# A change to a kernel

A Trainium2 kernel in raw Bass. Each change is traced through the code before it is run; then its result is given, and at the end why.

## The inputs

From the reference program:

~~~python
kernel_name = 'mk_decoder_postln_d1_seqx_r4_b64eb7'
~~~

The reference program's inputs, by name, type and shape:

~~~text
x: float32 [16, 256, 256]
ctx_1024: float32 [16, 256, 256]
L0_attn_w_qkv: float32 [768, 256]
L0_attn_w_out: float32 [256, 256]
L0_xattn_wq_w: float32 [256, 256]
L0_xattn_wq_b: float32 [256]
L0_xattn_wk_w: float32 [256, 256]
L0_xattn_wk_b: float32 [256]
L0_xattn_wv_w: float32 [256, 256]
L0_xattn_wv_b: float32 [256]
L0_ffn_router_prob: float32 [4, 512, 4]
L0_ffn_norm_w: float32 [256]
L0_ffn_norm_b: float32 [256]
L0_ffn_q_w: float32 [256, 256]
L0_ffn_q_b: float32 [256]
L0_ffn_k_w: float32 [256, 256]
L0_ffn_k_b: float32 [256]
L0_ffn_v_w: float32 [256, 256]
L0_ffn_v_b: float32 [256]
L0_ffn_o_w: float32 [256, 256]
L0_ffn_o_b: float32 [256]
~~~

## The kernel

This version passes the check below. Parts that the changes do not touch are left out, as marked.

~~~python
from contextlib import ExitStack
import concourse.bass as bass
from concourse import mybir
F32 = mybir.dt.float32
BF16 = mybir.dt.bfloat16
ALU = mybir.AluOpType
ACT = mybir.ActivationFunctionType
AX = mybir.AxisListType
NB, S, D = 16, 256, 256
P = 128
H1, D1 = 16, D // 16
H3, D3 = 8, D // 8
PREFIX = 16
EPS = 1e-5
NEG = -1.0e30
STACK_ROWS = (((0, 3, 1), (3, 5, 1), (5, 6, 1)), ((1, 6, 2), (2, 5, 2), (0, 1, 1)))
MROW = 96
NESTED = ((128, 0, 0, 128), (64, 0, 128, 192), (32, 0, 192, 256), (128, 1, 0, 64))
NESTED_OUT = ((0, 128, 0, 0, 128), (0, 64, 0, 128, 256), (0, 64, 1, 0, 64), (64, 128, 1, 0, 32))
Q3_USED = (256, 192, 128, 128, 64, 64, 64, 64)
ROWS3 = 4
T3_COLS = tuple(Q3_USED[u] + Q3_USED[ROWS3 + u] for u in range(ROWS3))
def rows3(u):
    return slice(D3 * u, D3 * u + D3)
def place3(h):
    m, u = h // ROWS3, h % ROWS3
    return u, (0 if m == 0 else Q3_USED[u])
LAG = {"P": 0, "A": 1, "B": 2, "C1": 2, "C": 3}
CONST_COLS = {}
# ... lines 30 to 34 left out
CONST_W = _at
def build(nc, xT, x, ctxT, consts, w1_qkvT, w1_oT, w2_q, w2_k, w2_vT, b2, bv2, w3_qT, w3_kT, w3_vT,
          w3_oT, b3, bv3, bo3, out):
    with ExitStack() as ctx:
        def sb(name, shape, dt=F32):
            return ctx.enter_context(nc.sbuf_tensor(name, shape, dt))
        def psum(name, shape):
            return ctx.enter_context(nc.psum_tensor(name, shape, F32))
        def sem(name):
            return ctx.enter_context(nc.semaphore(name))
        stacks1_dram = nc.dram_tensor("stacks1_dram", [2, 6, D, S], BF16, kind="Internal").ap()
# ... lines 46 to 56 left out
        CST = sb("CST", [P, CONST_W])
        ident = CST[:, CONST_COLS["ident"][0]:CONST_COLS["ident"][1]]
        identb = sb("identb", [P, P], BF16)
        MASKS = {"mask_q0": ("causal",) * 4, "mask_k0": ("bandT",) * 2}
# ... lines 61 to 65 left out
        XT = sb("XT", [P, 2, S])
        XR = sb("XR", [P, 2, D])
# ... lines 68 to 73 left out
        nmaxp1 = sb("nmaxp1", [P, 2, 32], BF16)
# ... lines 75 to 81 left out
        CT = sb("CT", [P, 2, S])
        X1T, QK2 = sb("X1T", [P, 2, S]), sb("QK2", [P, 2, S])
        V2 = sb("V2", [P, 2, D])
# ... lines 85 to 91 left out
        XN = sb("XN", [P, 2, S])
# ... lines 93 to 114 left out
        xT_in, x_in, ctxT_in = sem("xT_in"), sem("x_in"), sem("ctxT_in")
# ... lines 116 to 118 left out
        proj1, scores1, mrows1, scoresT1, pv1, attn1 = (
            sem(n) for n in ("proj1", "scores1", "mrows1", "scoresT1", "pv1", "attn1"))
        proj2, attn2 = sem("proj2"), sem("attn2")
# ... lines 122 to 125 left out
        v1_ready, v2_ready, xn_ready = sem("v1_ready"), sem("v2_ready"), sem("xn_ready")
# ... lines 127 to 133 left out
        evac1, max1, msplit1, mcopy1, norm1, ln1 = (
            sem(n) for n in ("evac1", "max1", "msplit1", "mcopy1", "norm1", "ln1"))
        rec2, max2, ln2, rows2 = sem("rec2"), sem("max2"), sem("ln2"), sem("rows2")
        rowsums2 = sem("rowsums2")
# ... lines 138 to 143 left out
        FILLS = {"A2_0": ("r1", "A", max1, N_SC1, N_SC1 - 1), "A2_1": ("r0", "A", max1, N_SC1, N_SC1),
                 "C1v": ("m1", "C", v3_plain, 1, 1),
                 "V2": ("m1", "B", v2_ready, 1, 1),
                 "X1T": ("m0", "B", act2, N_ACT2, 1), "QK2": ("m0", "B", act2, N_ACT2, 3),
                 "Pq": ("a0", "P", evac1, N_EV1, 1), "S2": ("m0", "B", act2, N_ACT2, 5),
                 "C2_0": ("r0", "C", max3, N_SC3, N_SC3), "C2_1": ("r1", "C", max3, N_SC3, N_SC3),
                 "Pk": ("a1", "P", evac1, N_EV1, 2), "PT2": ("m0", "B", pT2, 1, 1),
                 "Y2": ("m0", "B", ln2, N_LN2, 2), "mT1": ("r0", "A", mcopy1, 2, 1),
                 "mT3": ("r1", "C", mcopy3, 1, 1), "Pv": ("m1", "P", v1_ready, 1, 1),
                 "C3_0": ("r0", "C", exp3, N_T3, N_T3), "C3_1": ("r1", "C", exp3, N_T3, N_T3),
# ... lines 154 to 156 left out
        BANKS = {"m0": misc[:, 0, :], "m1": misc[:, 1, :], "r0": row_ps[:, 0, :], "r1": row_ps[:, 1, :],
                 "a0": acc[:, 0].rearrange("p i q -> p (i q)"), "a1": acc[:, 1].rearrange("p i q -> p (i q)"),
                 "c0": col_ps[:, 0, :], "c1": col_ps[:, 1, :]}
        ROW_BANKS3 = ("r0", "r1", "c0", "c1")
        COL_BANKS3 = ("c0", "c1", "r0", "r1")
        COL_BANKS1 = ("c0", "c1", "r1")
        def bank_of(fill):
            return BANKS[FILLS[fill][0]]
        def fixed(t):
            return type(t) is int
        def on(stage, t):
            return not fixed(t) or 0 <= t - LAG[stage] < NB
        def draining(t):
            return fixed(t) and t - LAG["A"] >= NB
        def first_Z(t):
            return fixed(t) and t == LAG["B"]
        def early(t):
            return fixed(t) and t == 1
        def wait(eng, s, n):
            if not fixed(n) or n > 0:
                eng.wait_ge(s, n)
        def bank_free(pe, t, fill):
            order = list(FILLS)
            n = order.index(fill)
            same = [m for m in range(len(order)) if FILLS[order[m]][0] == FILLS[fill][0]]
            if not fixed(t):
                m = same[same.index(n) - 1]
                _, stage, s, per, after = FILLS[order[m]]
                pe.wait_ge(s, (t - LAG[stage] - (0 if m < n else 1)) * per + after)
                return
            for m in same:
                _, stage, s, per, after = FILLS[order[m]]
                seq = min(t - LAG[stage] - (0 if m < n else 1), NB - 1)
                if seq >= 0:
                    pe.wait_ge(s, seq * per + after)
        def steps(eng, run):
            for t in range(4):
                run(t, t % 2)
            with eng.Fori(4, NB - 3, 2) as t:
                run(t, 0)
                run(t + 1, 1)
            for t in range(NB - 2, NB + LAG["C"]):
                run(t, t % 2)
        def wait_weights(eng, t):
            if fixed(t) and t == 1:
                eng.wait_ge(weights_in, 16 * 6)
            if fixed(t) and t == 2:
                eng.wait_ge(weights3_in, 16 * 10)
        block = ctx.enter_context(nc.Block())
        @block.sync
        def _(sp):
            n = 0
            def load(dst, src, landed):
                sp.dma_start(dst, src).then_inc(landed, 16)
            def load_weights(pairs, landed):
                for dst, src in pairs:
                    load(dst[:], src.rearrange("(k p) o -> p k o", p=P), landed)
# ... lines 214 to 221 left out
            def load_weights3():
                load_weights(((W3q, w3_qT), (W3k, w3_kT), (W3v, w3_vT), (W3o, w3_oT)), weights3_in)
                load(B3[:], b3, weights3_in)
                load(B3v[:], bv3.partition_broadcast(P), weights3_in)
                sp.wait_ge(pool_ready, 8)
                for r0, r1, tile, f0, f1 in NESTED_OUT:
                    load(B3o[r0:r1, tile, f0:f1], bo3[f0:f1].partition_broadcast(r1 - r0), weights3_in)
            def run(t, odd):
                p, a, c = (t - LAG[x] for x in ("P", "A", "C"))
                def count(n):
                    return n if fixed(n) else sp.snap(n)
                def bounce_out(i, part, ready, n, wrote):
                    first, end, step = STACK_ROWS[i][part]
                    copies = len(range(first, end, step))
                    sp.wait_ge(ready, n)
                    sp.dma_start(stacks1_dram[i, first:end:step].rearrange("s (p m) t -> p s (m t)", p=P),
                                 parts1[:, i, part:part + 1, :, :].rearrange("p s m t -> p s (m t)")
                                 .broadcast_to([P, copies, 2 * S])).then_inc(wrote, 16)
                def stack(dst, i, wrote):
                    sp.wait_ge(wrote, count(48 * p + 48))
                    sp.dma_start(dst[0:MROW].rearrange("p h t -> p (h t)"), stacks1_dram[i].rearrange(
                        "s (d h) t -> (s d) (h t)", d=D1)).then_inc(stacks1_in, 16)
                def next_input():
                    if on("A", t):
                        wait(sp, proj2, count(4 * a))
                    sp.wait_ge(proj1, count(3 * p + 3))
                    sp.dma_start(XT[:], xT[:, :, bass.ds(count(p * S + S), S)]).then_inc(xT_in, 16)
                    if on("A", t):
                        sp.dma_start(CT[:], ctxT[:, :, bass.ds(count(a * S), S)]).then_inc(ctxT_in, 16)
                if on("A", t):
                    wait(sp, ln1, count((a - 1) * N_LN1 + 2))
# ... lines 253 to 270 left out
                if fixed(t) and t + 1 >= NB and on("A", t):
                    sp.wait_ge(proj2, 4 * a)
                    sp.dma_start(CT[:], ctxT[:, :, a * S:a * S + S]).then_inc(ctxT_in, 16)
                if fixed(t) and t == 0:
                    load_weights3()
# ... lines 276 to 278 left out
            steps(sp, run)
            sp.wait_ge(out_stored, 16 * NB)
        @block.gpsimd
        def _(pool):
# ... lines 283 to 288 left out
            def select(t, g, block):
                a = t - LAG["A"]
                n = 2 * g + block
                pool.wait_ge(exp1, N_T1 * a + 3 * g + 2 + block)
                nc.gpsimd.tensor_tensor(pool_fence[:, n:n + 1], minus_half[:, 0:1], minus_half[:, 0:1], ALU.add)
                if block == 0:
                    p = PT1[:, g, 0:2, :].rearrange("p f (u w q) -> p (f u) w q", u=2, w=2)[:, :, 0, :]
                else:
                    p = PT1[:, g, 2, :].rearrange("p (u q) -> p u q", u=4)
                nc.gpsimd.affine_select(p, p, [[0, 4], [1, P]], ALU.is_ge, fill_zero, base=0,
                                        channel_multiplier=-1).then_inc(select1, 1)
            fill_zero = pool.to_reg(0.0)
            def low_part(rest, parts, mid, low, i, n):
                pool.wait_ge(mid, n)
                nc.gpsimd.tensor_tensor(parts[:, i, 2, :, :].rearrange("p m t -> p (m t)"), rest[:, i, :],
                                        parts[:, i, 1, :, :].rearrange("p m t -> p (m t)"),
                                        ALU.subtract).then_inc(low, 1)
            def root(i, ready, n, seq, norms=1):
                pool.wait_ge(ready, n)
                nc.gpsimd.tensor_tensor(rstd[:, i:i + norms, :], vare[:, i:i + norms, :],
                                        minus_half[:, 0:2 * norms].rearrange("p (n q) -> p n q", q=2), ALU.pow)\
                    .then_inc(rstd_ready[i], 1)
                pool.wait_ge(rstd_ready[i], 2 * seq + 1)
                nc.gpsimd.tensor_tensor(shift[:, i:i + norms, :], rstd[:, i:i + norms, :],
                                        nmean[:, i:i + 1, :].broadcast_to([P, norms, 2]), ALU.mult)\
                    .then_inc(rstd_ready[i], 1)
# ... lines 315 to 352 left out
        def _(act):
            def mid_part(rest, parts, evac, n, mid, i):
                act.wait_ge(evac, n)
                nc.scalar.activation(parts[:, i, 1, :, :].rearrange("p m t -> p (m t)"), rest[:, i, :],
                                     ACT.Copy).then_inc(mid, 1)
            def norm_end(i, y, dst, seq, ready, root=None):
                act.wait_ge(rstd_ready[i if root is None else root], 2 * seq + 2)
                for q in range(2):
                    nc.scalar.activation(dst[:, q, :], y[:, q, :], ACT.Identity, bias=shift[:, i, q:q + 1],
                                         scale=rstd[:, i, q:q + 1]).then_inc(ready, 1)
            def biased(dst, fill):
                for m in range(2):
                    nc.scalar.activation(dst[:, m, :], bank_of(fill)[:, m * S:m * S + S],
                                         ACT.Identity, bias=Bqk[:, m:m + 1]).then_inc(act2, 1)
            def high_part(t, i, fill):
                act.wait_ge(proj1, 3 * t + 1 + i)
                wait(act, (q_out1, k_out1)[i], 48 * t)
                nc.scalar.activation(parts1[:, i, 0, :, :].rearrange("p m t -> p (m t)"), bank_of(fill),
                                     ACT.Copy).then_inc(high1, 1)
            def copy_V1(t, odd):
                act.wait_ge(proj1, 3 * t + 3)
                if fixed(t):
                    act.wait_ge(pool_ready, 1)
                wait(act, pv1, 4 * (t - LAG["A"]))
                nc.scalar.activation(V1[:, odd].rearrange("p k h e -> p (k h) e")[:, :, 0:D1],
                                     bank_of("Pv").rearrange("p (m d) -> p m d", d=D1),
                                     ACT.Copy).then_inc(v1_ready, 1)
            def run(t, odd):
                wait_weights(act, t)
                b = t - LAG["B"]
                if on("C", t):
                    norm_end(1, Y2, X2x2, t - LAG["C"], x2_ready)
                if on("C", t):
                    act.wait_ge(proj3, 4 * (t - LAG["C"]) + 4)
                    wait(act, v3_ready, t - LAG["C"])
                    nc.scalar.activation(V3_plain[:].rearrange("p m f -> p (m f)"), bank_of("C1v"),
                                         ACT.Copy).then_inc(v3_plain, 1)
                if on("B", t):
                    norm_end(0, Y1, X1, b, x1_ready)
                    act.wait_ge(proj2, 4 * b + 1)
                    nc.scalar.activation(V2[:].rearrange("p m f -> p (m f)"), bank_of("V2"),
                                         ACT.Copy).then_inc(v2_ready, 1)
                    act.wait_ge(proj2, 4 * b + 2)
                    nc.scalar.activation(X1T[:].rearrange("p m t -> p (m t)"), bank_of("X1T"),
                                         ACT.Copy).then_inc(act2, 1)
                    act.wait_ge(rows2, 3 * b + 1)
                    for q in range(2):
                        nc.scalar.activation(unused2[:, q, :], XU2[:, q, :], ACT.Copy, accum_out=rowsum2[:, q:q + 1])\
                            .then_inc(rowsums2, 1)
                    act.wait_ge(proj2, 4 * b + 3)
                    biased(QK2, "QK2")
                if on("P", t):
                    high_part(t, 0, "Pq")
                if on("B", t):
                    act.wait_ge(max2, 4 * b + 4)
                    for q, (lo, hi) in enumerate(((0, 128), (128, 384))):
                        nc.scalar.activation(P2[:].rearrange("p c k -> p (c k)")[:, lo:hi],
                                             bank_of("S2")[:, lo:hi], ACT.Exp,
                                             bias=bias2[:, q:q + 1], scale=1.0 / 16.0,
                                             accum_out=sum2[:, q:q + 1]).then_inc(act2, 1)
                if on("P", t):
                    high_part(t, 1, "Pk")
                if on("B", t):
                    act.wait_ge(attn2, 2 * b + 1)
                    nc.scalar.activation(PT2[:].rearrange("p c k -> p (c k)"), bank_of("PT2")[:, 0:384],
                                         ACT.Copy).then_inc(pT2, 1)
                a, c = t - LAG["A"], t - LAG["C"]
                if on("P", t):
                    mid_part(rest1, parts1, evac1, N_EV1 * t + 1, mid1, 0)
                for k in range(2):
                    if on("C", t):
                        for u in range(2):
                            act.wait_ge(scoresT3, N_T3 * c + 3 * k + u + 1)
                            nc.scalar.activation(PT3[:, k, u, 0:T3_COLS[u]], col_ps[:, u, 0:T3_COLS[u]], ACT.Exp,
                                                 scale=1.0 / 16.0).then_inc(exp3, 1)
                        act.wait_ge(scoresT3, N_T3 * c + 3 * k + 3)
                        nc.scalar.activation(PT3[:, k, 2:4, 0:T3_COLS[2]], row_ps[:, :, 0:T3_COLS[2]], ACT.Exp,
                                             scale=1.0 / 16.0).then_inc(exp3, 1)
# ... lines 431 to 433 left out
                for j in range(N_T1):
                    if on("B", t) and j == (7 if first_Z(t) else 2):
                        norm_end(2, Y2, Z2, b, z2_ready, root=1)
                    if on("A", t):
                        act.wait_ge(scoresT1, N_T1 * a + j + 1)
                        if j == 0:
                            wait(act, pv1, 4 * a)
                        nc.scalar.activation(PT1[:, j // 3, j % 3, :], BANKS[COL_BANKS1[j % 3]], ACT.Exp,
                                             scale=0.25).then_inc(exp1, 1)
                if on("C1", t):
                    c1 = t - LAG["C1"]
                    for i in range(2):
                        act.wait_ge(proj3, 4 * c1 + 2 + i)
                        for m in range(2):
                            nc.scalar.activation((Q3, K3)[i][:, m, :], bank_of(("C1q", "C1k")[i])[:, m * S:m * S + S],
                                                 ACT.Identity, bias=B3[:, 2 + i, m:m + 1]).then_inc(qk3_ready, 1)
                if on("C", t):
                    wait(act, out_stored, 16 * c)
                    norm_end(3, Y3, OUT, c, out_ready)
                if fixed(t) and t == 0:
                    fold2()
            def fold2():
                act.wait_ge(folded2, 1)
                nc.scalar.activation(W2qk[:].rearrange("p m j -> p (m j)"), BANKS["m0"], ACT.Copy)\
                    .then_inc(fold_ready2, 1)
                nc.scalar.activation(Wqbk[:], BANKS["m1"][:, 0:D], ACT.Copy).then_inc(fold_ready2, 1)
                nc.scalar.activation(Bqk[:], BANKS["m1"][:, D:D + 3], ACT.Copy).then_inc(fold_ready2, 1)
            steps(act, run)
        @block.vector
        def _(dve):
# ... lines 464 to 466 left out
            def prepare_constants():
                nc.vector.tensor_copy(bk_wide[:], B2[:, 1, :].unsqueeze(2).broadcast_to([P, 2, P])).then_inc(const_ready, 1)
                nc.vector.tensor_copy(identb[:], ident).then_inc(const_ready, 1)
                for n, blocks in MASKS.items():
                    for i, block_mask in enumerate(blocks):
                        nc.vector.tensor_copy(masks[n][:, i * P:i * P + P], cst(block_mask)).then_inc(const_ready, 1)
                dve.wait_ge(low1, 2)
                for i in range(2):
                    nc.vector.tensor_copy(K1[MROW:P, i, :, :], cst("pick1", MROW, P).unsqueeze(2).broadcast_to([32, H1, S]))\
                        .then_inc(const_ready, 1)
                nc.vector.tensor_copy(pick3[:], cst("pick3").unsqueeze(2).broadcast_to([P, H3, P]))\
                    .then_inc(const_ready, 1)
            def norm_stats(i, y, s):
                for q in range(2):
                    nc.vector.bn_stats(stats[:, i, q, :], y[:, q, :]).then_inc(s, 1)
            def norm_aggregate(i, s, n):
                dve.wait_ge(s, n + 2)
                nc.vector.memset(fence[:, N_SC1 + i:N_SC1 + i + 1], 0.0)
                for q in range(2):
                    nc.vector.bn_aggr(mv[:, i, q, :], stats[:, i, q, :]).then_inc(s, 1)
            def norm_moments(i, s, n):
                dve.wait_ge(s, n + 4)
                nc.vector.tensor_scalar(vare[:, i, :], mv[:, i, :, 1], EPS, None, ALU.add).then_inc(s, 1)
                nc.vector.tensor_scalar(nmean[:, i, :], mv[:, i, :, 0], -1.0, None, ALU.mult).then_inc(s, 1)
            def norm_moments_twice(i, s, n):
                dve.wait_ge(s, n + 4)
                var = mv[:, i, :, 1]
                nc.vector.tensor_scalar(vare[:, i, :], var, EPS, 0.25, ALU.add, ALU.mult).then_inc(s, 1)
                nc.vector.tensor_scalar(vare[:, i + 1, :], var, 1.0 + EPS, EPS * EPS, ALU.mult, ALU.add).then_inc(s, 1)
                nc.vector.tensor_scalar(nmean[:, i, :], mv[:, i, :, 0], -1.0, None, ALU.mult).then_inc(s, 1)
            def norm(i, y, s, base, n):
                norm_stats(i, y, s)
                norm_aggregate(i, s, base + n)
                norm_moments(i, s, base + n)
            def split_max(nmax, nmaxp, heads, maxes, n_max, split, base):
                dve.wait_ge(maxes, n_max)
                nc.vector.tensor_copy(nmaxp[:, :, 0:heads], nmax[:]).then_inc(split, 1)
                dve.wait_ge(split, base + 1)
                nc.vector.tensor_tensor(nmaxp[:, :, heads:2 * heads], nmax[:], nmaxp[:, :, 0:heads],
                                        ALU.subtract).then_inc(split, 1)
            def maxima3_first(c, us):
                for u in us:
                    dve.wait_ge(scores3, N_SC3 * c + u + 1)
                    nc.vector.tensor_reduce(nmax3[:, 0].rearrange("p (m u) -> p m u", m=2)[:, :, u],
                                            BANKS[ROW_BANKS3[u]].rearrange("p (m k) -> p m k", m=2),
                                            AX.X, ALU.max, negate=True).then_inc(max3, 1)
            def maxima3_last(c):
                dve.wait_ge(scores3, N_SC3 * c + N_SC3)
                nc.vector.tensor_reduce(nmax3[:, 1, 0:2], row_ps[:, :, 0:S], AX.X, ALU.max, negate=True)\
                    .then_inc(max3, 1)
            def split_max3(c):
                each = nmax3[:].unsqueeze(2).broadcast_to([P, 2, ROWS3, H3])
                dve.wait_ge(max3, N_SC3 * c + N_SC3)
                nc.vector.tensor_copy(nmaxp3[:, :, :, 0:H3], each).then_inc(msplit3, 1)
                dve.wait_ge(msplit3, 2 * c + 1)
                nc.vector.tensor_tensor(nmaxp3[:, :, :, H3:2 * H3], each, nmaxp3[:, :, :, 0:H3],
                                        ALU.subtract).then_inc(msplit3, 1)
            def copy_max3(c):
                dve.wait_ge(mrows3, c + 1)
                nc.vector.tensor_copy(mrow3[:], bank_of("mT3").bitcast(BF16)[:, 0:S]).then_inc(mcopy3, 1)
            def copy_max(mrow, fill, ready, n, copied):
                dve.wait_ge(ready, n)
                nc.vector.tensor_copy(mrow[MROW:P, :], bank_of(fill)[MROW:P, :].bitcast(BF16)[:, 0:S])\
                    .then_inc(copied, 1)
            def spread_max(mrow, dst, heads, copied, n):
                dve.wait_ge(copied, n)
                nc.vector.tensor_copy(dst, mrow[MROW:P, :].unsqueeze(1).broadcast_to([32, heads, S]))\
                    .then_inc(copied, 1)
            def row_maxima(j, heads, dst, scores, n, done):
                dve.wait_ge(scores, n)
                nc.vector.tensor_reduce(dst, row_ps[:, (j + 1) % 2, :].rearrange("p (h k) -> p h k", h=heads),
                                        AX.X, ALU.max, negate=True).then_inc(done, 1)
            def masked_maxima(j, nmax, scores, n):
                dve.wait_ge(scores, n)
                nc.vector.memset(fence[:, j:j + 1], 0.0)
                for u in range(2):
                    h = 2 * (j - 4) + u
                    last = nc.vector.tensor_tensor_reduce(
                        unused[:, h, :], row_ps[:, (j + 1) % 2, u * S:u * S + S], mask_last[:], -1.0, 3.0e38,
                        ALU.add, ALU.min, nmax[:, 1, h:h + 1])
                last.then_inc(max1, 1)
            def rest1_of(t, i, fill):
                dve.wait_ge(high1, 2 * t + i + 1)
                nc.vector.tensor_tensor(rest1[:, i, :], bank_of(fill), parts1[:, i, 0, :, :].rearrange(
                    "p m t -> p (m t)"), ALU.subtract).then_inc(evac1, 1)
            def divide1(a, half):
# ... lines 553 to 565 left out
            def divide3(c):
                dve.wait_ge(pv3, c + 1)
                for half, n in ((0, 0), (1, 6)):
                    places = [x for x in NESTED if x[1] == half]
                    for rows, k, t0, t1 in places:
                        nc.vector.reciprocal(rsum3[0:rows, k, t0:t1], acc[0:rows, k, 1, t0:t1]).then_inc(norm3, 1)
                    dve.wait_ge(norm3, 8 * c + n + len(places))
                    for rows, k, t0, t1 in places:
                        nc.vector.tensor_tensor(OT3[0:rows, k, t0:t1], acc[0:rows, k, 0, t0:t1],
                                                rsum3[0:rows, k, t0:t1], ALU.mult).then_inc(norm3, 1)
            def norm_XN(c1):
                dve.wait_ge(proj3, 4 * c1 + 1)
                for rows, k, t0, t1 in NESTED:
                    nc.vector.tensor_scalar(XN[0:rows, k, t0:t1], bank_of("Z")[0:rows, k * S + t0:k * S + t1],
                                            B3[0:rows, 0, k:k + 1], B3[0:rows, 1, k:k + 1],
                                            ALU.mult, ALU.add).then_inc(xn_ready, 1)
            def maxima2(b):
                dve.wait_ge(proj2, 4 * b + 4)
                for q, (lo, hi) in enumerate(((0, 128), (128, 384))):
                    nc.vector.tensor_reduce(nmax2[:, q:q + 1], bank_of("S2")[:, lo:hi], AX.X, ALU.max,
                                            negate=True).then_inc(max2, 1)
                dve.wait_ge(max2, 4 * b + 2)
                dve.wait_ge(rows2, 3 * b + 3)
                nc.vector.tensor_tensor(nmaxr2[:], nmax2[:], row2[:], ALU.subtract).then_inc(max2, 1)
                dve.wait_ge(max2, 4 * b + 3)
                nc.vector.scalar_tensor_tensor(out=bias2[:], in0=nmaxr2[:], scalar=1.0 / 16.0, in1=row2_16[:],
                                               op0=ALU.mult, op1=ALU.add).then_inc(max2, 1)
            def run(t, odd):
                wait_weights(dve, t)
                if fixed(t) and t == 1:
                    dve.wait_ge(pool_ready, 8)
                    prepare_constants()
# ... lines 598 to 600 left out
                for j in range(N_SC1):
# ... lines 602 to 605 left out
                    if on("B", t) and j == 0:
                        dve.wait_ge(attn1, b + 1)
                        dve.wait_ge(x_in, 16 * b + 16)
                        for q in range(2):
                            nc.vector.tensor_tensor(Y1[:, q, :], bank_of("A4")[:, q * D:q * D + D], XR[:, q, :],
                                                    ALU.add).then_inc(ln1, 1)
                        dve.wait_ge(ln1, N_LN1 * b + 2)
                        norm_stats(0, Y1, ln1)
                    if on("B", t) and j == 1:
                        norm_aggregate(0, ln1, N_LN1 * b + 2)
                    if on("B", t) and j == 2:
                        norm_moments(0, ln1, N_LN1 * b + 2)
                if on("A", t):
                    split_max(nmax1, nmaxp1, H1, max1, N_SC1 * a + N_SC1, msplit1, 2 * a)
                if on("C", t):
                    maxima3_first(c, (0, 1))
                if on("B", t) and draining(t):
                    maxima2(b)
                if on("C", t):
                    maxima3_first(c, (2, 3))
                if on("B", t) and not draining(t):
                    maxima2(b)
                if on("C", t):
                    maxima3_last(c)
                    split_max3(c)
                if on("P", t) and not early(t):
                    rest1_of(t, 0, "Pq")
                if on("C", t):
                    copy_max3(c)
                if on("A", t):
                    copy_max(mrow1, "mT1", mrows1, a + 1, mcopy1)
                if on("P", t) and not early(t):
                    rest1_of(t, 1, "Pk")
                if on("A", t):
                    spread_max(mrow1, Q1[MROW:P, 1 - odd, :, :], H1, mcopy1, 2 * a + 1)
                if on("B", t):
# ... lines 642 to 648 left out
                    for q in range(2):
                        nc.vector.scalar_tensor_tensor(out=Y2[:, q, :], in0=bank_of("Y2")[:, q * D:q * D + D],
                                                       scalar=rsum2[:, q:q + 1], in1=X1b[:, q, :],
                                                       op0=ALU.mult, op1=ALU.add).then_inc(ln2, 1)
# ... lines 653 to 655 left out
                    norm_moments_twice(1, ln2, N_LN2 * b + 2)
                if on("C1", t) and draining(t):
                    norm_XN(c1)
                if on("C", t):
                    divide3(c)
                if on("C1", t) and not draining(t):
                    norm_XN(c1)
                if on("C", t):
# ... lines 664 to 676 left out
        def _(pe):
            mm = nc.tensor.matmul
            def tokens_by_feature(fill, w, xt, i, cols=S):
                m, k = i // 2, i % 2
                n = S if k == 0 else cols
                return mm(bank_of(fill)[:, m * S:m * S + n], w[:, k, m * P:m * P + P], xt[:, k, 0:n],
                          start=(k == 0), stop=(k == 1), skip_group_check=True)
            def features_by_token(fill, w, xt, q, parts=range(2)):
                for k in parts:
                    last = mm(bank_of(fill)[:, q * D:q * D + D], xt[:, k, q * P:q * P + P], w[:, k, 0:D],
                              start=(k == 0), stop=(k == 1))
                return last
            def turn(fill, src):
                for k in range(2):
                    for q in range(2):
                        last = nc.tensor.transpose(bank_of(fill)[:, k * S + q * P:k * S + q * P + P],
                                                   src[:, q, k * P:k * P + P], ident)
                return last
            def project(t, fill, ready, n, w, xt, i, done):
                if i == 0:
                    pe.wait_ge(ready, n)
                    bank_free(pe, t, fill)
                last = tokens_by_feature(fill, w, xt, i)
                if i == 3:
                    last.then_inc(done, 1)
            def Z(t):
                c = t - LAG["C1"]
                pe.wait_ge(z2_ready, 2 * c + 2)
                bank_free(pe, t, "Z")
                turn("Z", Z2).then_inc(proj3, 1)
            def C1_qk(t, fill, w):
                c = t - LAG["C1"]
                pe.wait_ge(xn_ready, 4 * c + 4)
                bank_free(pe, t, fill)
                for i in range(4):
                    last = tokens_by_feature(fill, w, XN, i, P)
                last.then_inc(proj3, 1)
            def C1_v(t):
                bank_free(pe, t, "C1v")
                bank = bank_of("C1v")
                mm(bank[:, 0:D], XN[:, 0, 0:P], W3v[:, 0, :], start=True, stop=False)
                mm(bank[:, 0:D], XN[:, 1, 0:P], W3v[:, 1, :], start=False, stop=True)
                mm(bank[:, D:2 * D], XN[:, 0, P:S], W3v[:, 0, :], start=True, stop=True).then_inc(proj3, 1)
            def A2_scores(t, j, q1, k1):
# ... lines 721 to 739 left out
                last.then_inc(scores1, 1)
            def keep_busy(n, bank):
                for _ in range(n):
                    mm(BANKS[bank], idle_work[:, 0:P], idle_work[:], start=True, stop=True)
            def C2_first(t):
# ... lines 745 to 748 left out
                if fixed(t):
                    wait(pe, exp1, N_T1 * (min(t - LAG["A"], NB)))
                else:
                    pe.wait_ge(exp1, N_T1 * (t - LAG["A"]))
                for m in range(2):
# ... lines 754 to 758 left out
            def C2_last(t):
                c = t - LAG["C"]
                pe.wait_ge(max3, N_SC3 * c + 2)
                for u in range(2):
                    last = mm(row_ps[:, u, 0:S], Q3[rows3(u), 0, P:S], K3[rows3(u), 0, :], start=True, stop=True)
                last.then_inc(scores3, 1)
            def turn_max(t, stage, fill, split, nmaxp, ready):
                bank_free(pe, t, fill)
                pe.wait_ge(split, 2 * (t - LAG[stage]) + 2)
                rows = bank_of(fill)[MROW:P, :].bitcast(BF16)
                for q in range(2):
                    last = nc.tensor.transpose(rows[:, q * P:q * P + P], nmaxp[:, q, :], identb[:])
                last.then_inc(ready, 1)
            def turn_max3(t):
                bank_free(pe, t, "mT3")
                pe.wait_ge(msplit3, 2 * (t - LAG["C"]) + 2)
                rows = bank_of("mT3").bitcast(BF16)
                for q in range(2):
                    last = nc.tensor.transpose(rows[:, q * P:q * P + P],
                                               nmaxp3[:, q].rearrange("p u e -> p (u e)"), identb[:])
                last.then_inc(mrows3, 1)
            def turn_X1(t):
                pe.wait_ge(x1_ready, 2 * (t - LAG["B"]) + 2)
                bank_free(pe, t, "X1T")
                turn("X1T", X1).then_inc(proj2, 1)
            def S2(t):
                pe.wait_ge(act2, N_ACT2 * (t - LAG["B"]) + 3)
                bank_free(pe, t, "S2")
                bank = bank_of("S2")
                mm(bank[:, 0:P], identb[:], masks["mask_q0"][:, 0:P], start=True, stop=False)
                for k in range(2):
                    mm(bank[:, 0:P], QK2[:, k, 0:P], CT[:, k, 0:P], start=False, stop=(k == 1))
                mm(bank[:, S:S + P], identb[:], masks["mask_q0"][:, 0:P], start=True, stop=False,
                   skip_group_check=True)
                for k in range(2):
                    last = mm(bank[:, P:P + S], QK2[:, k, P:S], CT[:, k, :], start=False, stop=(k == 1),
                              skip_group_check=True)
                last.then_inc(proj2, 1)
            def V2_projection(t, i):
                if i == 0:
                    pe.wait_ge(ctxT_in, 16 * (t - LAG["B"]) + 16)
                    bank_free(pe, t, "V2")
                last = features_by_token("V2", W2v, CT, i // 2, (i % 2,))
                if i == 3:
                    last.then_inc(proj2, 1)
            def turn_P2(t):
                pe.wait_ge(act2, N_ACT2 * (t - LAG["B"]) + 5)
                bank_free(pe, t, "PT2")
                for i in range(3):
                    last = nc.tensor.transpose(bank_of("PT2")[:, i * P:i * P + P], P2[:, i, :], ident)
                last.then_inc(attn2, 1)
            def Y2_product(t):
                b = t - LAG["B"]
                pe.wait_ge(pT2, b + 1)
                pe.wait_ge(v2_ready, b + 1)
                bank_free(pe, t, "Y2")
                bank = bank_of("Y2")
                mm(bank[:, 0:D], PT2[:, 0, :], V2[:, 0, :], start=True, stop=True)
                mm(bank[:, D:2 * D], PT2[:, 1, :], V2[:, 0, :], start=True, stop=False)
                mm(bank[:, D:2 * D], PT2[:, 2, :], V2[:, 1, :], start=False, stop=True).then_inc(attn2, 1)
            def C3_scores(t, k):
                c = t - LAG["C"]
                if k == 0:
                    pe.wait_ge(mcopy3, c + 1)
                    bank_free(pe, t, "C3_0")
                    bank_free(pe, t, "C3_1")
                else:
                    pe.wait_ge(exp3, N_T3 * c + 3)
                keys = slice(k * P, k * P + P)
                heads = [(h, *place3(h)) for h in range(H3)]
                for h, u, col in heads:
                    mm(BANKS[COL_BANKS3[u]][:, col:col + Q3_USED[h]], K3[rows3(u), h // ROWS3, keys],
                       Q3[rows3(u), h // ROWS3, 0:Q3_USED[h]], start=(h < ROWS3), stop=False, skip_group_check=True)
                for h, u, col in heads:
                    last = mm(BANKS[COL_BANKS3[u]][:, col:col + Q3_USED[h]], pick3[rows3(u), h, :],
                              mrow3[rows3(u), 0:Q3_USED[h]], start=False, stop=(h >= ROWS3), skip_group_check=True)
                    if h >= ROWS3 and u != 2:
                        last.then_inc(scoresT3, 1)
            def C3_products(t, k):
                c = t - LAG["C"]
                if k == 0:
                    pe.wait_ge(v3_ready, c + 1)
                    if fixed(t):
                        pe.wait_ge(evac1, N_EV1 * min(t + 1, NB))
                        pe.wait_ge(norm1, N_NORM1 * min(t - LAG["A"], NB))
                        wait(pe, norm3, 8 * c)
                    else:
# ... lines 846 to 886 left out
            def A3_products(t, g, v1):
# ... lines 888 to 891 left out
                if g == 0:
                    pe.wait_ge(v1_ready, a + 1)
                    if fixed(t):
                        wait(pe, norm1, N_NORM1 * a)
                        pe.wait_ge(evac1, N_EV1 * min(t + 1, NB))
                if even and (not fixed(t) or t >= LAG["C"]):
                    pe.wait_ge(norm3, 8 * (t - LAG["C"]) + (6 if g == 0 else 8))
                pe.wait_ge(select1, N_SEL1 * a + 2 * g + 1)
                for u in range(4):
# ... lines 901 to 908 left out
            def P_v(t, i):
                if i == 0:
                    if fixed(t) and t == 0:
                        pe.wait_ge(w1v_in, 16)
                    bank_free(pe, t, "Pv")
                last = features_by_token("Pv", W1[:, :, 2 * D:3 * D], XT, i // 2, (i % 2,))
                if i == 3:
                    last.then_inc(proj1, 1)
            def A4(t, half):
                pe.wait_ge(norm1, N_NORM1 * (t - LAG[("A", "B")[half]]) + (4, 8)[half])
                if half == 0:
                    bank_free(pe, t, "A4")
                for q in range(2):
                    last = mm(bank_of("A4")[:, q * D:q * D + D], OT1[:, half, q * P:q * P + P], W1o[:, half, :],
                              start=(half == 0 and q == 0), stop=(half == 1), skip_group_check=True)
                if half == 1:
                    last.then_inc(attn1, 1)
            def C4(t):
                pe.wait_ge(norm3, 8 * (t - LAG["C"]) + 8)
                bank_free(pe, t, "C4")
                bank = bank_of("C4")
                mm(bank[:, 0:D], OT3[:, 0, 0:P], W3o[:, 0, :], start=True, stop=False)
                mm(bank[:, 0:D], OT3[:, 1, 0:P], W3o[:, 1, :], start=False, stop=True)
                mm(bank[:, D:D + P], OT3[:, 0, P:S], W3o[:, 0, 0:P], start=True, stop=True).then_inc(attn3, 1)
# ... lines 933 to 949 left out
            def run(t, odd):
                b = t - LAG["B"]
                q1, k1, v1 = Q1[:, 1 - odd], K1[:, 1 - odd], V1[:, 1 - odd]
                def Pq(i, first=False):
                    if on("P", t) and early(t) == first:
                        project(t, "Pq", xT_in, 16 * t + 16, W1[:, :, 0:D], XT, i, proj1)
                def Pk(i, first=False):
                    if on("P", t) and early(t) == first:
                        project(t, "Pk", xT_in, 16 * t + 16, W1[:, :, D:2 * D], XT, i, proj1)
                def Pv(i, first=False):
                    if on("P", t) and early(t) == first:
                        P_v(t, i)
                last_one, second_last = fixed(t) and t == NB + LAG["C"] - 1, fixed(t) and t == NB + LAG["C"] - 2
                if early(t):
                    pe.wait_ge(fold_ready2, 3)
                    keep_busy(6, "c1")
                    for projection in (Pq, Pk, Pv):
                        for i in range(4):
# ... lines 968 to 971 left out
                def Q2_(i):
                    if on("B", t):
                        project(t, "QK2", act2, N_ACT2 * b + 1, W2qk, X1T, i, proj2)
                def scores(g, f):
                    if on("A", t):
                        A3_scores(t, g, f, q1, k1)
                def products(g):
                    if on("A", t):
                        A3_products(t, g, v1)
                for j in range(N_SC1):
                    if on("A", t):
                        A2_scores(t, j, q1, k1)
                    if j == 0 and on("B", t):
                        A4(t, 1)
                    if j == 1 and on("C", t) and not last_one:
                        C1_v(t)
                    if j == 2:
                        Pq(0)
                    if 3 <= j <= 6 and on("B", t):
                        V2_projection(t, j - 3)
                    if j == 7 and on("B", t):
                        turn_X1(t)
                    if j in (8, 9):
                        Pq(j - 7)
                    if j == 9:
                        Pq(3)
                    if j >= 10:
                        Q2_(2 * j - 20)
                        Q2_(2 * j - 19)
                Pk(0)
                if on("C", t):
# ... lines 1003 to 1008 left out
                if last_one:
                    pe.wait_ge(ln3, N_LN3 * (NB - 2) + 4)
                    keep_busy(3, "m0")
                if on("C", t):
                    C2_last(t)
                Pk(2)
                Pk(3)
                Pv(0)
                Pv(1)
                if second_last:
                    pe.wait_ge(v2_ready, NB)
                    keep_busy(4, "m1")
                if on("B", t):
                    turn_P2(t)
                if early(t):
                    keep_busy(4, "c1")
                if on("A", t):
                    turn_max(t, "A", "mT1", msplit1, nmaxp1, mrows1)
                if last_one:
                    keep_busy(5, "m0")
                if on("C", t):
                    turn_max3(t)
                Pv(2)
                Pv(3)
                if last_one:
                    keep_busy(2, "m0")
                if on("B", t) and draining(t):
                    Y2_product(t)
                if on("C", t):
                    C3_scores(t, 0)
                if on("B", t) and not draining(t):
                    Y2_product(t)
                if last_one:
                    keep_busy(3, "m0")
                if second_last:
                    keep_busy(3, "m1")
                if early(t):
                    keep_busy(5, "c1")
                if on("C", t):
                    C3_scores(t, 1)
                    C3_products(t, 0)
                scores(0, 0)
                scores(0, 1)
                if on("C1", t) and draining(t):
                    Z(t)
                if on("C", t):
                    C3_products(t, 1)
                scores(0, 2)
                if on("C1", t) and draining(t):
                    C1_qk(t, "C1q", W3q)
                    C1_qk(t, "C1k", W3k)
                scores(1, 0)
                scores(1, 1)
                if on("C1", t) and not draining(t) and not first_Z(t):
                    Z(t)
                scores(1, 2)
# ... lines 1065 to 1072 left out
                if last_one:
                    keep_busy(10, "m0")
                if on("C", t):
                    C4(t)
# ... lines 1077 to 1092 left out
def layer_constants():
    import numpy as np
    c = np.zeros((P, CONST_W), np.float32)
    def put(name, a, rows=slice(None)):
        c[rows, CONST_COLS[name][0]:CONST_COLS[name][1]] = a
# ... lines 1098 to 1104 left out
    for name, heads in (("pick1", H1), ("pick3", H3)):
# ... lines 1106 to 1108 left out
        put(name, np.tile(pick, (P // 32, 1)))
    return c
def kernel(**inputs):
# ... lines 1112 to 1116 left out
    def by_feature(a):
        return a.reshape(NB * S, 2, P).transpose(2, 1, 0)
    def by_token(a):
        return a.reshape(NB * 2, P, D).transpose(1, 0, 2)
    def halves(*vs):
        return np.stack([v.reshape(2, P) for v in vs]).transpose(2, 0, 1)
# ... lines 1123 to 1138 left out
    args = [nc.dram_tensor(f"in_{k}", v.shape, mybir.dt.from_np(v.dtype), kind="ExternalInput").ap()
            for k, v in arrays.items()]
    out = nc.dram_tensor("out", (P, NB * 2, D), F32, kind="ExternalOutput").ap()
# ... lines 1142 to 1146 left out
~~~

## The check

Each version is built for the chip and then run in the instruction-level simulator with its race detector on. The run must end, and the outputs must be finite and agree with the reference within bounds. A version can fail by a data race, a semaphore race, a deadlock, NaN or inf, wrong values, a read of memory that it has not written, or a refusal by the build. The simulator fills memory that was never written with NaN and refuses most reads of bytes that still belong to an earlier tile. The race detector takes semaphore waits and drains, with what follows from them, as order. Queue order serves between TensorE's matmuls and transposes, except in the row-tile case below; on another engine it does not order a compute instruction's write after an earlier compute instruction's read, whatever the distance. It also counts as data races, when nothing orders them, two engines on one PSUM bank and 32-partition quadrant, reads included; two matmuls from different row tiles of one tiling mode into one bank and quadrant; and two Pool instructions in which different Q7 cores both read or both write the same 16 partitions, the cores being counted from each operand's start partition. A wait on an engine's compute instruction covers its earlier compute instructions. Most reads of SBUF or PSUM bytes last written under another tensor's name are refused, padding included.

## Change 1, to the kernel above

~~~diff
--- before.py
+++ after.py
@@ -168,6 +168,8 @@
             return not fixed(t) or 0 <= t - LAG[stage] < NB
         def draining(t):
             return fixed(t) and t - LAG["A"] >= NB
+        def without_P(t):
+            return fixed(t) and t == NB
         def first_Z(t):
             return fixed(t) and t == LAG["B"]
         def early(t):
@@ -369,6 +371,10 @@
                 wait(act, (q_out1, k_out1)[i], 48 * t)
                 nc.scalar.activation(parts1[:, i, 0, :, :].rearrange("p m t -> p (m t)"), bank_of(fill),
                                      ACT.Copy).then_inc(high1, 1)
+            def copy_V2(n):
+                act.wait_ge(proj2, n)
+                nc.scalar.activation(V2[:].rearrange("p m f -> p (m f)"), bank_of("V2"),
+                                     ACT.Copy).then_inc(v2_ready, 1)
             def copy_V1(t, odd):
                 act.wait_ge(proj1, 3 * t + 3)
                 if fixed(t):
@@ -389,17 +395,16 @@
                                          ACT.Copy).then_inc(v3_plain, 1)
                 if on("B", t):
                     norm_end(0, Y1, X1, b, x1_ready)
-                    act.wait_ge(proj2, 4 * b + 1)
-                    nc.scalar.activation(V2[:].rearrange("p m f -> p (m f)"), bank_of("V2"),
-                                         ACT.Copy).then_inc(v2_ready, 1)
-                    act.wait_ge(proj2, 4 * b + 2)
+                    if not without_P(t):
+                        copy_V2(4 * b + 1)
+                    act.wait_ge(proj2, 4 * b + (1 if without_P(t) else 2))
                     nc.scalar.activation(X1T[:].rearrange("p m t -> p (m t)"), bank_of("X1T"),
                                          ACT.Copy).then_inc(act2, 1)
                     act.wait_ge(rows2, 3 * b + 1)
                     for q in range(2):
                         nc.scalar.activation(unused2[:, q, :], XU2[:, q, :], ACT.Copy, accum_out=rowsum2[:, q:q + 1])\
                             .then_inc(rowsums2, 1)
-                    act.wait_ge(proj2, 4 * b + 3)
+                    act.wait_ge(proj2, 4 * b + (2 if without_P(t) else 3))
                     biased(QK2, "QK2")
                 if on("P", t):
                     high_part(t, 0, "Pq")
@@ -410,6 +415,8 @@
                                              bank_of("S2")[:, lo:hi], ACT.Exp,
                                              bias=bias2[:, q:q + 1], scale=1.0 / 16.0,
                                              accum_out=sum2[:, q:q + 1]).then_inc(act2, 1)
+                if without_P(t):
+                    copy_V2(4 * b + 4)
                 if on("P", t):
                     high_part(t, 1, "Pk")
                 if on("B", t):
@@ -579,8 +586,8 @@
                     nc.vector.tensor_scalar(XN[0:rows, k, t0:t1], bank_of("Z")[0:rows, k * S + t0:k * S + t1],
                                             B3[0:rows, 0, k:k + 1], B3[0:rows, 1, k:k + 1],
                                             ALU.mult, ALU.add).then_inc(xn_ready, 1)
-            def maxima2(b):
-                dve.wait_ge(proj2, 4 * b + 4)
+            def maxima2(t, b):
+                dve.wait_ge(proj2, 4 * b + (3 if without_P(t) else 4))
                 for q, (lo, hi) in enumerate(((0, 128), (128, 384))):
                     nc.vector.tensor_reduce(nmax2[:, q:q + 1], bank_of("S2")[:, lo:hi], AX.X, ALU.max,
                                             negate=True).then_inc(max2, 1)
@@ -619,12 +626,12 @@
                     split_max(nmax1, nmaxp1, H1, max1, N_SC1 * a + N_SC1, msplit1, 2 * a)
                 if on("C", t):
                     maxima3_first(c, (0, 1))
-                if on("B", t) and draining(t):
-                    maxima2(b)
+                if on("B", t) and (draining(t) or without_P(t)):
+                    maxima2(t, b)
                 if on("C", t):
                     maxima3_first(c, (2, 3))
-                if on("B", t) and not draining(t):
-                    maxima2(b)
+                if on("B", t) and not draining(t) and not without_P(t):
+                    maxima2(t, b)
                 if on("C", t):
                     maxima3_last(c)
                     split_max3(c)
@@ -783,6 +790,8 @@
                 turn("X1T", X1).then_inc(proj2, 1)
             def S2(t):
                 pe.wait_ge(act2, N_ACT2 * (t - LAG["B"]) + 3)
+                if without_P(t):
+                    pe.wait_ge(ctxT_in, 16 * (t - LAG["B"]) + 16)
                 bank_free(pe, t, "S2")
                 bank = bank_of("S2")
                 mm(bank[:, 0:P], identb[:], masks["mask_q0"][:, 0:P], start=True, stop=False)
@@ -987,7 +996,7 @@
                         C1_v(t)
                     if j == 2:
                         Pq(0)
-                    if 3 <= j <= 6 and on("B", t):
+                    if 3 <= j <= 6 and on("B", t) and not without_P(t):
                         V2_projection(t, j - 3)
                     if j == 7 and on("B", t):
                         turn_X1(t)
@@ -1018,15 +1027,21 @@
                 if second_last:
                     pe.wait_ge(v2_ready, NB)
                     keep_busy(4, "m1")
+                if without_P(t):
+                    for i in range(4):
+                        V2_projection(t, i)
+                    turn_max(t, "A", "mT1", msplit1, nmaxp1, mrows1)
+                    turn_max3(t)
+                    C3_scores(t, 0)
                 if on("B", t):
                     turn_P2(t)
                 if early(t):
                     keep_busy(4, "c1")
-                if on("A", t):
+                if on("A", t) and not without_P(t):
                     turn_max(t, "A", "mT1", msplit1, nmaxp1, mrows1)
                 if last_one:
                     keep_busy(5, "m0")
-                if on("C", t):
+                if on("C", t) and not without_P(t):
                     turn_max3(t)
                 Pv(2)
                 Pv(3)
@@ -1034,8 +1049,10 @@
                     keep_busy(2, "m0")
                 if on("B", t) and draining(t):
                     Y2_product(t)
-                if on("C", t):
+                if on("C", t) and not without_P(t):
                     C3_scores(t, 0)
+                if without_P(t):
+                    keep_busy(3, "a0")
                 if on("B", t) and not draining(t):
                     Y2_product(t)
                 if last_one:
~~~

### Trace

1. The diff in order.
 - `without_P(t)`: new predicate, true only for fixed t = 16 (NB).
 - ACT: `copy_V2(n)` is factored out (bank m1, V2, proj2, v2_ready). At t = 16 it leaves the head of stage B and follows the exp of S2. The proj2 thresholds for X1T and QK2 drop by one.
 - DVE: `maxima2(t, b)` waits for 4b+3 at t = 16 and runs before `maxima3_first(c, (2, 3))`.
 - PE `S2`: gains a ctxT_in wait at t = 16.
 - PE `run` at t = 16: V2_projection leaves j = 3..6. After C2_last come V2_projection, turn_max, turn_max3 and C3_scores(0), all before turn_P2. `keep_busy(3, "a0")` comes before Y2_product.

2. Stages at t = 16: P is off (16 is not < 16), a = 15, b = 14, c = 13. `draining(16)` tests 15 >= 16, false. `last_one` is t = 18 and `second_last` is t = 17. In the Fori loop t is not an int, so `without_P` is False and the old order and counts remain. At t = 17 the old order also stands.

3. Do the proj2 counts agree? Earlier steps leave 56. New PE increments at t = 16: turn_X1 57, Q2 58, S2 59, V2 60. ACT waits 4b+1 = 57 for X1T, 58 for QK2 and 60 for `copy_V2(4 * b + 4)`; DVE waits 59 for S2. Each matches its producer. At t = 17 V2 takes 61, as before. Every increment of proj2 comes from PE, whose matmuls complete in program order as the Trainium skill's tensor engine page states, so no other increment can meet a threshold.

4. CT. Formerly V2_projection's `pe.wait_ge(ctxT_in, 16 * (t - LAG["B"]) + 16)` stood ahead of S2, which also reads CT. With V2 moved, does S2 read CT unordered with its load? The added line waits for 240, the load for item 14, before S2's matmuls. The reverse direction: the sync engine at t = 16 has `sp.wait_ge(proj2, 4 * a)` = 60 before overwriting CT with item 15. Count 60 is now V2's last matmul, later than S2's reads. Both readers are covered.

5. Bank m1 for V2 at its new place. `bank_free` waits for C1v with seq 13, v3_plain >= 14, and Pv with seq min(15, 15), v1_ready >= 16. C1_v(16) is issued at j = 1 and its copy sits at the top of ACT's step, ahead of everything in stage B. Pv does not run at t = 16, so nothing printed fills m1 between the old and the new place. V2 in SBUF was last read by Y2_product at t = 15, earlier on PE than proj2 = 60, so the overwrite is ordered.

6. Does ACT or PE block the other? ACT at t = 16: X1T (57), rowsums, QK2 (58), exp of S2 (max2 >= 60), copy_V2 (proj2 60), then attn2 >= 29, then the PT3 exps. PE: turn_X1, Q2, S2, C2_last, V2 (60), turn_max, turn_max3, C3_scores(0), turn_P2. V2_projection needs no V2 copy from this step. turn_P2 waits act2 >= 5·14+5, which ACT issued before copy_V2. Y2_product wants pT2 >= 15 and v2_ready >= 15, both given before ACT turns to the exps. C3_scores(1) wants exp3 at 13·N_T3+3; ACT reaches those once PT2 is copied. No cycle.

7. DVE in that order: split_max, maxima3_first (0, 1), maxima2, maxima3_first (2, 3), maxima3_last, split_max3, copy_max3, copy_max, spread_max. C2_last needs only the first two max3 counts, which come before maxima2. Could maxima2 wait on an S2 that itself waits for maxima (2, 3)? S2's printed waits are act2, ctxT_in and m0's owners, none of them max3. The exact S2 call is in left-out lines; draining steps use this same DVE order, and even an S2 behind C2_last would need only the first two maxima. rows2 >= 45 depends on X1 work in partly left-out lines, with no printed link to V2.

8. C3_scores(0) ahead of turn_P2. It needs mcopy3 >= 14 and, through mT1 in r0 with seq 15, mcopy1 >= 31. turn_max waits msplit1 >= 32 and r0's max3 counts for item 13, turn_max3 waits msplit3 >= 28; both transposes precede C3_scores on PE. DVE then runs copy_max3 followed by copy_max without any wait for turn_P2. PE has mrows1 signalled before, so both copies proceed. c0 and c1 were last read by maxima (2, 3), ahead of copy_max3 on DVE, and the wait covers them. PT3 is overwritten only after scoresT3, later on PE than the item 12 products.

9. `keep_busy(3, "a0")` writes the whole bank with no wait of its own. Who may still read a0? DVE in divide1 for item 14: A4(16, 1) waited norm1 for item 14 at +8. DVE in divide3 for item 12: C4(15) waited norm3 >= 104. Pq of item 15: ACT's high part is waited by DVE's rest1_of at t = 15, and the mcopy1 wait inside C3_scores(0) covers every earlier DVE instruction. Is something live in a0? Pq is absent at t = 16, and divide3 for item 13 waits pv3, given by C3_products later on PE. If A4, whose bank is in left-out lines, lay in a0, its DVE read at j = 0 is also covered by mcopy1.

10. Do the idle matmuls leave bits that spoil accumulation? The skill's PSUM page says a starting matmul clears the bank's bits for the quadrants it writes. Pq fills a0 completely in ordinary steps, so some of its bits are set before the products there too. The products' first flags are partly left out; the printed change brings no new kind of state. The output is 512 columns, one bank, and idle_work already feeds this same call shape.

11. ACT and DVE on m0: maxima2 reads S2 after 59, the exps wait max2 >= 60, turn_P2 waits both exps. P2 and bias2 are overwritten behind the same chain. `maxima2` has both call sites updated, and the two guards are complementary, so it runs once per step.

12. Forecast: the riskiest new access is the unguarded a0 write, closed by the norm1 and norm3 waits already passed in A4(16, 1) and C4(15) and by mcopy1 in C3_scores(0). The lost CT order is closed by the new ctxT_in wait, and the renumbered proj2 waits agree. No fault was found in the printed lines; what remains is the left-out proj2 and bank assignments. The version should pass.

Verdict before the run: it passes the check (chance of passing: 88 in 100).

### Result

The version passed the check. It also gave the right result on a Trainium2 chip.

## Why change 1 passed

A near version failed with a data race:

~~~text
RaceCondition: Single-core race (core 0)
READ(CT) without proper synchronization with prior op WRITE(CT) that updates ctxT_in to 240, but this READ only waited on ctxT_in >= 224. The prior op is SDMA packets on HWDGE queue of SP (qSPDynamicHW) engines 0,1,2,3,4,5,6,7,8,9,10,11,12,13,14,15 (#204 on engine 0).
Prior Instruction I-358 :  SP DMACopy wait:S[proj2]>=56 out=[dt.float32@CT_set:[[512, 128], [256, 2], [1, 256]]] in=[dt.float32@in_ctxT_set+3584:[[4096, 256], [1, 1], [1, 256]]] queue=qSPDynamicHW mode=Copy oob_is_err=True cce_op=AluOpType.bypass single_packet=False ant_dge_precooked=False  update:S[ctxT_in]+=16
[cut]
~~~

From that version to this one:

~~~diff
--- before.py
+++ after.py
@@ -791,4 +791,6 @@
             def S2(t):
                 pe.wait_ge(act2, N_ACT2 * (t - LAG["B"]) + 3)
+                if without_P(t):
+                    pe.wait_ge(ctxT_in, 16 * (t - LAG["B"]) + 16)
                 bank_free(pe, t, "S2")
                 bank = bank_of("S2")
~~~

The riskiest place is PE's read of CT in `S2` at t = 16, where b = 14. Before the change, `V2_projection` ran first on PE, at j = 3 to 6, and its `pe.wait_ge(ctxT_in, 16 * (t - LAG["B"]) + 16)`, here 240, also covered the later `S2` matmuls that read `CT[:, k, 0:P]`. The change moves `V2_projection` behind `S2` at this step, so that cover is gone. The added lines in `S2`, under `if without_P(t):`, wait for the same 240.

The near version lacks exactly those two lines. Its message says that a READ(CT) "only waited on ctxT_in >= 224" while the load "updates ctxT_in to 240". The 224 is 16·13 + 16, the wait left from item 13 in the step before. The prior DMA waits `proj2>=56`, which is 4·14, so it is the load of item 14. The message does not name the reading instruction; it is likely an `S2` matmul.

The rule comes from the message and the DMA skill page: only the full increment of 16 shows that a load has landed. In the other direction, the load of item 15 waits `sp.wait_ge(proj2, 4 * a)`, 60, which the moved `V2_projection` now gives after `S2` has read CT.

The trace in hindsight. Step 4 decided it: it names the lost CT wait, recounts 240 and checks the overwrite behind 60. The other proj2 counts hold too: 57, 58, 59 and 60 match their waits at b = 14. Steps 7, 9 and 10 rested partly on left-out lines: the place of the `S2` call, the bank of A4 and the first flags of the products. The pass settles for the simulator that these give no race or wrong value, and the chip run gave the right result.

To carry over. When a block that carries a DMA wait is moved behind another reader of the same buffer on that engine, check that the reader now left in front waits for the load's full count itself.
